# A change to a kernel

A Trainium2 kernel in raw Bass. Each change is traced through the code before it is run; then its result is given, and at the end why.

## The inputs

From the reference program:

~~~python
kernel_name = 'mk_xattn_seq_d4_seqx_r4_0c6d8c'
~~~

The reference program's inputs, by name, type and shape:

~~~text
x: float32 [2, 1024, 256]
ctx_1024: float32 [2, 77, 256]
mask_1xS2_bf0: bool [1, 77]
L0_xattn_norm1_scale: float32 [256]
L0_xattn_norm2_scale: float32 [256]
L0_xattn_Wq: float32 [256, 256]
L0_xattn_bq: float32 [256]
L0_xattn_Wk: float32 [256, 256]
L0_xattn_bk: float32 [256]
L0_xattn_Wv: float32 [256, 256]
L0_xattn_bv: float32 [256]
L0_xattn_Wz: float32 [256, 256]
L0_xattn_bz: float32 [256]
L0_xattn_Wgz: float32 [256, 256]
L0_xattn_bgz: float32 [256]
L0_xattn_Wgh: float32 [256, 256]
L0_xattn_bgh: float32 [256]
L0_xattn_Wg1: float32 [256, 64]
L0_xattn_bg1: float32 [64]
L0_xattn_Wg2: float32 [64, 256]
L0_xattn_bg2: float32 [256]
L0_xattn_Wgc1: float32 [256, 64]
L0_xattn_bgc1: float32 [64]
L0_xattn_Wgc2: float32 [64, 256]
L0_xattn_bgc2: float32 [256]
L0_xattn_Awq: float32 [256, 256]
L0_xattn_abq: float32 [256]
L0_xattn_Awk: float32 [256, 256]
L0_xattn_abk: float32 [256]
L0_xattn_Awv: float32 [256, 256]
L0_xattn_abv: float32 [256]
L0_xattn_Awo: float32 [256, 256]
L0_xattn_abo: float32 [256]
L0_xattn_Wf1: float32 [256, 1024]
L0_xattn_bf1: float32 [1024]
L0_xattn_Wf2: float32 [1024, 256]
L0_xattn_bf2: float32 [256]
L1_xattn_norm1_w: float32 [256]
L1_xattn_norm1_b: float32 [256]
L1_xattn_norm2_w: float32 [256]
L1_xattn_norm2_b: float32 [256]
L1_xattn_norm3_w: float32 [256]
L1_xattn_norm3_b: float32 [256]
L1_xattn_gamma1: float32 [256]
L1_xattn_gamma2: float32 [256]
L1_xattn_fc1_w: float32 [4, 256]
L1_xattn_fc1_b: float32 [4]
L1_xattn_fc2_w: float32 [256, 4]
L1_xattn_fc2_b: float32 [256]
L2_xattn_Wq: float32 [256, 256]
L2_xattn_bq: float32 [256]
L2_xattn_Wk: float32 [256, 256]
L2_xattn_bk: float32 [256]
L2_xattn_Wv: float32 [256, 256]
L2_xattn_bv: float32 [256]
L2_xattn_Wo: float32 [256, 256]
L2_xattn_ln_gamma: float32 [256]
L2_xattn_ln_beta: float32 [256]
L3_xattn_m_norm_w: float32 [256]
L3_xattn_in_proj_w: float32 [256, 1288]
L3_xattn_conv_w: float32 [768, 4]
L3_xattn_conv_b: float32 [768]
L3_xattn_dt_bias: float32 [8]
L3_xattn_A_log: float32 [8]
L3_xattn_D_skip: float32 [8]
L3_xattn_gnorm_w: float32 [512]
L3_xattn_out_proj_w: float32 [512, 256]
L3_xattn_ca_ln_w: float32 [256]
L3_xattn_ca_ln_b: float32 [256]
L3_xattn_Wq: float32 [256, 256]
L3_xattn_Wk: float32 [256, 256]
L3_xattn_Wv: float32 [256, 256]
L3_xattn_Wo: float32 [256, 256]
~~~

## The kernel

This version passes the check below. Parts that the changes do not touch are left out, as marked.

~~~python
from contextlib import ExitStack
import numpy as np
import concourse.bass as bass
from concourse import mybir
F32 = mybir.dt.float32
BF16 = mybir.dt.bfloat16
I32 = mybir.dt.int32
U8 = mybir.dt.uint8
ALU = mybir.AluOpType
ACT = mybir.ActivationFunctionType
AX = mybir.AxisListType
P = 128
B, S, D, M = 2, 1024, 256, 77
DC = D // P
T = 512
J = S // T
# ... lines 17 to 23 left out
SWEEPS_BF, SWEEPS_F = 2, 3
TOL = 2.0 ** -20
STEEP = 64.0
def layout():
    vec, at = {}, 0
# ... lines 29 to 31 left out
                    ("bq2", 2), ("bk2", 2), ("bv2", 2), ("lg2", 2), ("lb2", 2), ("mnw", 2), ("convw", 24),
                    ("convb", 6), ("dtb", 1), ("alog", 1), ("dskip", 4), ("gnw", 4), ("caw", 2), ("cab", 2)):
        vec[name] = (at, at + n)
        at += n
# ... lines 36 to 43 stand in the diff
    for name, n in (("Win", 2 * 1288), ("Wdt", 64), ("Wout", 1024), ("Wq3", 512), ("Wk3", 512), ("Wv3", 512), ("Wo3", 512)):
        mats[name] = (1, at1, at1 + n)
        at1 += n
    at2 = 0
    for name, n in (("Wq2", 512), ("Wk2", 512), ("Wv2", 512), ("Wo2", 512)):
        mats[name] = (2, at2, at2 + n)
        at2 += n
    return vec, at, mats, (at0, at1, at2)
CONST = {"ident": (0, 128), "mean": (128, 256), "last": (256, 384),
         "future": (396, 524), "ones": (524, 652), "steep": (390, 391), "eps6": (652, 653), "eps5": (653, 654), "neg": (660, 661), "sel": (661, 665), "half": (665, 667), "head": (667, 675), "row": (675, 678), "same": (678, 806), "copy": (806, 934), "pick": (934, 938), "unit": (938, 942), "later": (942, 943), "first": (943, 944)}
# ... lines 54 to 93 left out
def xattn_stack_kernel(nc, xT, ctxT, mask, maskc, vecs, m0, m1, m2, rows6, consts, outT):
    vcol, nvec, mats, sizes = layout()
    with ExitStack() as ctx:
        def sb(name, shape, dt=F32):
            return ctx.enter_context(nc.sbuf_tensor(name, shape, dt))
        sems = {}
        SHARED = (
            (("count", 1), ("q3b_mm", 1), ("sel_mm", J)),
            (("g_mm", B * J), ("xr_mm", 4 * J), ("o2_mm", 4 * J), ("y_mm3", 4 * J)),
# ... lines 103 to 120 stand in the diff
            (("us", 4), ("ra_ln", B), ("s71", 8)),
            (("ys", 4), ("ra_rt", B), ("yr0", 8)),
            (("p2", 18), ("ra_xn", B), ("yr1", 8)),
            (("mx4", B), ("y70", 8)),
# ... lines 125 to 141 left out
        before, home = {}, {}
# ... lines 143 to 154 left out
        def sem(name):
            name = home.get(name, name)
            if name not in sems:
                sems[name] = ctx.enter_context(nc.semaphore(name))
            return sems[name]
        def after(name, n):
            return sem(name), n + before.get(name, 0)
        X = sb("X", [P, DC, B, S])
# ... lines 163 to 165 left out
        WA = sb("WA", [P, sizes[0]])
        WB = sb("WB", [P, sizes[2]])
        KB = sb("KB", [P, B * S])
        VB = sb("VB", [P, B * 12 * P])
# ... lines 170 to 177 left out
        ps = ctx.enter_context(nc.psum_tensor("ps", [P, 8, 512], F32))
        def cn(name, rows=P):
            return CN[0:rows, CONST[name][0]:CONST[name][1]]
        def v(name, k=0):
            return VC[:, vcol[name][0] + k:vcol[name][0] + k + 1]
        def w(name, chunks):
            which, lo, hi = mats[name]
            return (WA, WA, WB)[which][:, lo:hi].rearrange("p (c n) -> p c n", c=chunks)
# ... lines 186 to 199 left out
        XN = c1.take(DC, B, S)
        H = c1.take(DC, B, J, T + 1)
        lower = c1.at
        Z = c1.take(DC, B, S)
        ZG = c1.take(DC, B, S)
        OPG = c1.take(DC, B, S)
        sweeps_at = c1.at
        UGB, GZB, AAB = ([c1.take(DC, T) for _ in range(B)] for _ in range(3))
        UG, GZ, AA = ([[a[:, mo, :] for mo in range(DC)] for a in both] for both in (UGB, GZB, AAB))
        HB = VB[:, 0:DC * B * J * (T + 2) // 2].bitcast(BF16).rearrange(
# ... lines 210 to 222 stand in the diff
        FLAG = sb("FLAG", [1, 4], I32)
        UX = sb("UX", [P, 4, DC, B])
        c1b = Carver(sweeps_at)
        SQ = [c1b.take(DC, T) for _ in range(B)]
# ... lines 227 to 231 left out
        c1c = Carver(DC * B * S)
# ... lines 233 to 236 left out
        QS = [c3.take(DC, T) for _ in range(B)]
# ... lines 238 to 321 left out
        WR, RR = (ef[1][:, k * T:(k + 1) * T] for k in range(2))
        WM, EEN = (VB[:, k * T:(k + 1) * T].rearrange("p (s n) -> p s n", s=SUB) for k in range(2))
        free = sizes[1]
        SQL = [WA[:, free + b * DC * T:free + (b + 1) * DC * T].rearrange("p (c t) -> p c t", c=DC) for b in range(B)]
# ... lines 326 to 333 stand in the diff
        MKC = sb("MKC", [P, 1], I32)
        ONE2 = sb("ONE2", [M, 2, 32])
        ONEP = {p: (CN[0:M, CONST["ones"][0]:CONST["ones"][0] + 32],) for p in ("a0", "a3")}
        ONEP["a2"] = (ONE2[:, 0, :], ONE2[:, 1, :])
        KEEP = sb("KEEP", [P, M])
        NEG3 = sb("NEG3", [P, HALF], BF16)
        ONESB = sb("ONESB", [P, P], BF16)
        class Chain:
# ... lines 342 to 344 left out
            def link(self, ins):
                self.n += 1
                ins.then_inc(self.sem, 1)
                self.eng.wait_ge(self.sem, self.j * self.PER + (self.base + self.n))
            def enter(self, j):
                self.base += self.n
                self.n, self.j = 0, j
            def turn(self):
                assert self.n < self.PER, self.n
                self.eng.sem_inc(self.sem, self.PER - self.n)
            def leave(self, trips):
                self.base += self.PER * trips
                self.n, self.j = 0, 0
        def mm(out, lhsT, rhs, first=True, last=True):
            return nc.tensor.matmul(out, lhsT, rhs, start=first, stop=last)
        def nk(j, per, k):
            return j * per + (k + 1)
# ... lines 362 to 372 left out
        def bank(b, k):
            return ps[:, 4 * b + k, :]
# ... lines 375 to 392 left out
        CHUNKS = {"a0": 0, "a2": 4 * J, "a3": 8 * J}
# ... lines 394 to 406 left out
        def norm_act(act, p, j, src, sq, eps, mean, xc=None, units=BS, at=bank, table=True):
# ... lines 408 to 413 left out
            for b in units:
                rt = RT_OF[p][b]
                act.wait_ge(*after("norm_ms", NORMS[p] + n2(j, b)))
                nc.scalar.activation(rt, at(b, 1), ACT.Ln, bias=cn(eps)).then_inc(sem("norm_ln"), 1)
                act.wait_ge(*after("norm_ln", NORMS[p] + n2(j, b)))
                nc.scalar.activation(rt, rt, ACT.Exp, scale=-0.5).then_inc(sem("norm_rt"), 1)
        def norm_dve(dve, p, j, src, rt, out, mean, xc=None, sq=None, units=BS, at=bank, between=None, then=None):
            if mean:
                for b in units:
                    nc.vector.tensor_tensor(sq[b][:, 0, :], src(b)[:, 0], src(b)[:, 1], ALU.add).then_inc(sem("norm_sum"), 1)
                for b in units:
                    dve.wait_ge(*after("norm_mean", CENTRED[p] + n2(j, b)))
                    nc.vector.tensor_tensor(xc[b], src(b), bc(at(b, 0), DC, 1), ALU.subtract).then_inc(sem("norm_xc"), 1)
# ... lines 427 to 458 left out
        def prep_dve(dve, p, bias):
            for g in range(2):
# ... lines 461 to 465 left out
                for k in range(PARTS[p]) if p != "a3" else ():
                    nc.vector.tensor_scalar(KF[:, k, g, :, :].rearrange("p b m -> p (b m)"), keys, v(bias, g),
# ... lines 468 to 470 left out
        def nset(p, j, i, b):
            return SETS[p] + nk(j, DC * PARTS[p] * B, i * B + b)
        def nchunk(p, j, g, b):
# ... lines 474 to 483 stand in the diff
                        pe.wait_ge(*after("att_mx", nset(p, j, i - 1, b)))
                    if i and not masked or p == "a0":
                        mm(bank(b, 0)[:, HALF:T], cn("ident"), CN[:, 0:T - HALF])
                    for r in range(4) if masked else ():
                        mm(bank(b, r)[:, 0:HALF], ONESB[32 * r:32 * r + 32, :], NEG3[32 * r:32 * r + 32, :], True, False)
                    for s in range(2) if PARTS[p] == 2 else ():
                        for r in range(4):
                            row = slice(32 * r, 32 * r + 32)
                            last = mm(bank(b, r)[:, 2 * s * M:2 * (s + 1) * M], qs[b][row, g, (2 * k + s) * P:(2 * k + s + 1) * P],
                                      KF[row, :, g, b, :])
                    for s in range(SUB) if PARTS[p] == 1 else ():
                        for r in range(4):
                            row = slice(32 * r, 32 * r + 32)
                            last = mm(bank(b, r)[:, s * M:(s + 1) * M], qs[b][row, g, s * P:(s + 1) * P], KF[row, k, g, b, :], not masked, s == SUB - 1 or not masked)
                    last.then_inc(sem("att_p1"), 1)
            for b in BS:
                pe.wait_ge(*after("att_mx", nset(p, j, len(sets) - 1, b)))
                for s in range(SUB):
                    last = nc.tensor.transpose(bank(b, 0)[:, s * P:(s + 1) * P], MXP[b][:, s, :], cn("ident"))
                last.then_inc(sem("att_mt"), 1)
        def attn_pe(pe, p, j, masked=False, qs=QS, ready=None, meanwhile=None, begun=False):
# ... lines 505 to 537 left out
        def attn_act(act, p, j, bias=0.0, table=True, meanwhile=None):
# ... lines 539 to 541 left out
            for g in range(DC):
                for k in range(PARTS[p]):
                    for b in BS:
                        act.wait_ge(*after("att_p2", nset(p, j, sets.index((g, k)), b)))
                        nc.scalar.activation(PTX[b][:, k], ps[0:M, 4 * b:4 * b + 4, :], ACT.Exp, bias=bias).then_inc(sem("att_ex"), 1)
                for b in BS:
                    act.wait_ge(*after("att_pv", nchunk(p, j, g, b)))
                    nc.scalar.activation(RTB[b], bank(b, 1), ACT.Ln).then_inc(sem("att_ln"), 1)
                    act.wait_ge(*after("att_ln", nchunk(p, j, g, b)))
# ... lines 551 to 559 stand in the diff
                                            ps[:, 4 * b:4 * b + 4, 0:HALF].rearrange("p r (s m) -> p r s m", m=M), AX.X, ALU.max, negate=True).then_inc(sem("att_mx"), 1)
            for b in BS:
                dve.wait_ge(*after("att_mt", nunit(p, j, b)))
                nc.vector.tensor_copy(MXT[b], bank(b, 0)).then_inc(sem("att_mc"), 1)
        def attn_dve(dve, p, j, meanwhile=None, first=None, then=None, begun=False):
            if not begun:
                maxima_dve(dve, p, j)
# ... lines 567 to 622 left out
        def xs(b, j):
            return X[:, :, b, tj(j)]
        @block.sync
        def _(sp):
            sp.dma_start(VC[:, :], vecs).then_inc(sem("ld_vec"), 16)
# ... lines 628 to 641 stand in the diff
            with sp.Fori(0, J) as j:
                for b in BS:
                    sp.wait_ge(*after("y", n2(j, b)))
                    sp.dma_start(outT[:, :, b, tj(j)], X[:, :, b, tj(j)]).then_inc(sem("st"), 16)
            sp.wait_ge(*after("st", 16 * B * J))
        @block.gpsimd
        def _(pool):
            nc.gpsimd.dma_start(X[:, :, :, :].rearrange("p c b s -> p (c b s)"), xT).then_inc(sem("ld_x"), 16)
            pool.wait_ge(*after("ld_vec", 16))
# ... lines 651 to 662 stand in the diff
                nc.gpsimd.tensor_tensor(pr, pr, bc(RS[:, q % B, q // B, 0:4], M, 2), ALU.mult).then_inc(sem("b1_pn"), 1)
            for q in BS:
                shares(q)
            pool.wait_ge(*after("x1", B * J))
            nc.gpsimd.memset(MX4.rearrange("p t n -> p (t n)"), 0.0).then_inc(sem("mz"), 1)
# ... lines 668 to 679 left out
            nc.gpsimd.memset(VB[:, 0:B * 1024], 0.0).then_inc(sem("mz"), 1)
            pool.wait_ge(*after("x3", 4 * J))
            for b in BS:
                nc.gpsimd.memset(STATE[b], 0.0).then_inc(sem("m0"), 1)
# ... lines 684 to 691 left out
            nc.gpsimd.memset(VB[:, 0:B * 1024], 0.0).then_inc(sem("mz"), 1)
        @block.tensor
        def _(pe):
# ... lines 695 to 722 left out
            for j in range(J):
# ... lines 724 to 761 left out
                for b in BS:
                    pe.wait_ge(*after("z", nk(j, 4, 2 * b + 1)))
# ... lines 764 to 769 left out
                for b in BS:
                    pe.wait_ge(*after("gg", n2(j, b)))
                    for k, (lo, mo, to) in enumerate(((0, 0, 3), (0, 1, 1), (64, 0, 0), (64, 1, 2))):
                        if k == 2:
                            pe.wait_ge(*after("zg", nk(j, 4, 2 * b + 1)))
                        mm(bank(b, to), WA[lo:lo + 64, mats["Wg2c"][1] + mo * P:mats["Wg2c"][1] + (mo + 1) * P], GG[b][lo:lo + 64, :]).then_inc(sem("gam_mm"), 1)
            pe.sem_inc(sem("hm"), 8)
            pe.wait_ge(*after("gam", 8 * J))
            def sweep(j, hin, wgt, between=None):
                for q in range(2 * B):
                    if q == B and between:
                        between()
                    jj, b = q // B, q % B
                    pe.wait_ge(*after("h", nk(j, 8, 2 * q + 1)))
                    if hin is HB and jj:
                        pe.wait_ge(*after("hstart", 1))
                    for mo in range(DC):
                        for c in range(DC):
                            last = mm(bank(b, 2 * jj + mo), wgt[:, c, mo * P:(mo + 1) * P], hin[:, c, b, jj, 0:T], c == 0, False)
                        last = mm(bank(b, 2 * jj + mo), cn("ident"), ZG[:, mo, b, jj * T:(jj + 1) * T], False, True)
                        last.then_inc(sem("hm"), 1)
            def memory():
# ... lines 792 to 803 left out
                values_pe(pe, "a0", w("Awv", 2))
                for m in range(DC):
                    for c in range(DC):
                        last = mm(ps[:, 7, m * D:(m + 1) * D], w("WqT", 2)[:, c, m * P:(m + 1) * P], w("Awq", 2)[:, c, :], c == 0, c == DC - 1)
                last.then_inc(sem("cq_mm"), 1)
                pe.wait_ge(*after("kv_kb", KEYS["a0"] + 2))
                pe.wait_ge(*after("kv_vs", LAYER["a0"] + 1))
                pe.wait_ge(*after("nf", 1))
                pe.wait_ge(*after("cq", 1))
# ... lines 813 to 830 stand in the diff
                    with pe.Fori(0, T) as t:
                        pe.wait_ge(*after("xh", t + jj * (T + 1)))
                        for mo in range(DC):
                            for c in range(DC):
# ... lines 835 to 841 stand in the diff
                for b in BS:
                    pe.wait_ge(*after("att_ctx", nchunk("a0", j, 1, b)))
                    for mo in range(DC):
                        for c in range(DC):
                            mm(bank(b, mo), feat(w("Awo", 2), c, mo), ST[b][:, c, :], c == 0, False)
                        for c in range(DC):
                            last = mm(bank(b, mo), feat(w("Wv", 2), c, mo), XN[:, c, b, tj(j)], False, c == DC - 1)
# ... lines 849 to 864 left out
            def mlp(j):
                items = MLP[j]
                for i in range(len(items) + 1):
                    for b in BS:
                        at = bank(b, i % 2)
                        if i >= 2 and i < len(items):
# ... lines 871 to 879 left out
                            else:
                                pe.wait_ge(*after("ff", nk(j, 16, 2 * read + b)))
# ... lines 882 to 892 left out
                        elif item is not None:
                            if item == 0:
                                pe.wait_ge(*after("norm_xn", NORMS["r2"] + n2(j, b)))
                                pe.wait_ge(*after("xr", n2(1, b)))
# ... lines 897 to 900 left out
                        if k in range(8):
                            pe.wait_ge(*after("ff", nk(j, 16, 2 * k + b)))
# ... lines 903 to 912 left out
            for b in BS:
                pe.wait_ge(*after("xr", n2(0, b)))
            spare(0, T)
            spare(0, 256)
# ... lines 917 to 922 stand in the diff
                spare(0, T)
            pe.wait_ge(*after("x1", B * J))
            for q in UNITS[B:]:
# ... lines 926 to 1193 left out
                    mm(ps[:, 7, :], cn("last"), RN[0]).then_inc(sem("een_mm"), 1)
# ... lines 1195 to 1255 left out
                        pe.wait_ge(sem("m0"), B)
# ... lines 1257 to 1305 left out
            pe.wait_ge(*after("att_q", CHUNKS["a3"] + 2 * B))
# ... lines 1307 to 1311 left out
            pe.wait_ge(*after("att_q", CHUNKS["a3"] + 4 * B))
# ... lines 1313 to 1316 left out
        def _(act):
            act.wait_ge(*after("ld_cn", 16))
            act.wait_ge(*after("ld_vec", 16))
            def squares1(q):
                b, span = part_of(q)
                nc.scalar.activation(SQR1[q], X[:, :, b, span], ACT.Square).then_inc(sem("norm_sq"), 1)
            def roots1(q):
                act.wait_ge(*after("norm_ms", NORMS["r1"] + q + 1))
                nc.scalar.activation(RTR1[q], ps[:, R1_BANK[q], :], ACT.Ln, bias=cn("eps6")).then_inc(sem("norm_ln"), 1)
                act.wait_ge(*after("norm_ln", NORMS["r1"] + q + 1))
                nc.scalar.activation(RTR1[q], RTR1[q], ACT.Exp, scale=-0.5).then_inc(sem("norm_rt"), 1)
# ... lines 1328 to 1343 left out
            nc.scalar.activation(GS, ps[:, 7, 0:P], ACT.Copy, scale=D ** -0.5).then_inc(sem("g6"), 1)
            act.wait_ge(*after("cn_ms", 1))
            nc.scalar.activation(CRT, ps[:, 5, 0:B * M], ACT.Ln, bias=cn("eps5")).then_inc(sem("cn_ln"), 1)
            act.wait_ge(*after("cn_ln", 1))
            nc.scalar.activation(CRT, CRT, ACT.Exp, scale=-0.5).then_inc(sem("cn_rt"), 1)
            for j in range(J):
                for b in BS:
                    for mo in range(DC):
                        act.wait_ge(*after("z_mm", nk(j, 4, 2 * b + mo)))
                        nc.scalar.activation(Z[:, mo, b, tj(j)], bank(b, 2 + mo), ACT.Identity, bias=v("bz", mo)).then_inc(sem("z"), 1)
                act.wait_ge(*after("wready", 1))
                for b in BS:
                    act.wait_ge(*after("g_mm", n2(j, b)))
                    nc.scalar.activation(GG[b], bank(b, 1), ACT.Gelu_apprx_tanh, bias=cb("gcb")).then_inc(sem("gg"), 1)
                for b in BS:
                    act.wait_ge(*after("z", nk(j, 4, 2 * b + 1)))
                    nc.scalar.activation(Z16[:, :, b, tj(j)], Z[:, :, b, tj(j)], ACT.Copy).then_inc(sem("z16"), 1)
                if j:
                    for b in BS:
                        act.wait_ge(*after("gclip", b + 1))
                        nc.scalar.activation(OPG[:, :, b, tj(0)], GB[b], ACT.Identity, bias=cn("ones")[:, 0:1]).then_inc(sem("opg"), 1)
                    act.wait_ge(*after("opg", B))
                act.wait_ge(*after("h", 8 + j * 4))
                for b in BS:
                    for mo in range(DC):
                        act.wait_ge(*after("zg", nk(j, 4, 2 * b + mo)))
                        nc.scalar.activation(U0[b][:, mo, :], ZG[:, mo, b, tj(j)], ACT.Sigmoid).then_inc(sem("g"), 1)
                for b in BS:
                    for k, (dst, bias, to) in enumerate(((GB[b][:, 0], v("bg2", 0), 3), (GB[b][:, 1], v("bg2", 1), 1),
                                                         (SQ[b][:, 0], v("bgc2", 0), 0), (SQ[b][:, 1], v("bgc2", 1), 2))):
                        act.wait_ge(*after("gam_mm", nk(j, 8, 4 * b + k)))
                        nc.scalar.activation(dst, bank(b, to), ACT.Sigmoid, bias=bias).then_inc(sem("gam"), 1)
            for b in BS:
                act.wait_ge(*after("o16", n2(1, b)))
                nc.scalar.activation(GB[b], GB[b], ACT.Relu, bias=CLIP[:, 0:1]).then_inc(sem("clip"), 1)
                act.wait_ge(*after("clip", 2 * b + 1))
                nc.scalar.activation(GB[b], GB[b], ACT.Relu, bias=CLIP[:, 1:2], scale=-1.0).then_inc(sem("clip"), 1)
                act.wait_ge(*after("clip", 2 * b + 2))
                nc.scalar.activation(OPG[:, :, b, tj(1)], GB[b], ACT.Identity, bias=CLIP[:, 2:3], scale=-1.0).then_inc(sem("opg"), 1)
            def gates(j, to=UG, between=None):
                for q in range(2 * B):
# ... lines 1385 to 1387 left out
                    for mo in range(DC):
                        act.wait_ge(*after("hm", nk(j, 8, 2 * q + mo)))
                        act.wait_ge(*after("h", nk(j, 8, 4 + 2 * q + mo)))
                        nc.scalar.activation(to[b][mo], bank(b, 2 * jj + mo), ACT.Sigmoid).then_inc(sem("g"), 1)
            def memory():
                prep_act(act, "a0")
                act.wait_ge(*after("cq_mm", 1))
                for k in range(DC):
                    ins = nc.scalar.activation(CQ[:, k, :], ps[:, 7, k * D:(k + 1) * D], ACT.Copy, scale=v("n1", k))
# ... lines 1397 to 1424 stand in the diff
                with act.Fori(0, S) as t:
                    act.wait_ge(*after("xu", t + 1))
                    nc.scalar.activation(UX[:, 0], UX[:, 0], ACT.Sigmoid).then_inc(sem("xg"), 1)
            act.wait_ge(*after("decided", 1))
            def queries(b):
                for mo in range(DC):
                    act.wait_ge(*after("q0_mm", nk(1, 4, 2 * b + mo)))
                    nc.scalar.activation(QS[b][:, mo, :], bank(b, 2 + mo), ACT.Identity, bias=cb("CQb", mo)).then_inc(sem("att_q"), 1)
            def squares(j, b):
                act.wait_ge(*after("xr", n2(j, b)))
                nc.scalar.activation(ST[b], xs(b, j), ACT.Square).then_inc(sem("norm_sq"), 1)
            def inverse_root(n, at, rt, eps):
                act.wait_ge(*after("norm_ms", n))
                nc.scalar.activation(rt, at, ACT.Ln, bias=cn(eps)).then_inc(sem("norm_ln"), 1)
                act.wait_ge(*after("norm_ln", n))
                nc.scalar.activation(rt, rt, ACT.Exp, scale=-0.5).then_inc(sem("norm_rt"), 1)
            def weighted(q):
                b, span = part_of(q)
                act.wait_ge(*after("norm_xn", NORMS["l1"] + q + 1))
                for c in range(DC):
                    nc.scalar.activation(X[:, c, b, span], XC1[q][:, c, :], ACT.Identity, bias=v("l1b2", c), scale=v("l1w2", c)).then_inc(sem("f"), 1)
# ... lines 1446 to 1452 left out
            def mlp(j):
                for i, item in enumerate(MLP[j]):
                    if item in ("square", "scores"):
                        nc.scalar.preload_act_table_set("natural_log_exp_and_others")
                    for b in BS:
# ... lines 1458 to 1466 left out
                        else:
                            act.wait_ge(*after("f1_mm", nk(j, 16, 2 * item + b)))
                            nc.scalar.activation(FH[b][item], bank(b, i % 2), ACT.Gelu_apprx_tanh, bias=v("bf1", item)).then_inc(sem("ff"), 1)
# ... lines 1470 to 1484 left out
            for q in UNITS[B:]:
                b, span = part_of(q)
                act.wait_ge(*after("norm_xn", NORMS["l1"] + q + 1))
                nc.scalar.activation(X[:, 0, b, span], XC1[q][:, 0, :], ACT.Identity, bias=v("l1b2", 0), scale=v("l1w2", 0)).then_inc(sem("f"), 1)
# ... lines 1489 to 1494 left out
            nc.scalar.activation(U5, ps[:, 0, :], ACT.Gelu, bias=v("fc1b")).then_inc(sem("h4"), 1)
# ... lines 1496 to 1498 left out
            nc.scalar.activation(VR, ps[:, 4, :], ACT.Ln, bias=cn("eps5")).then_inc(sem("v_ln"), 1)
            act.wait_ge(*after("v_ln", 1))
            nc.scalar.activation(VR, VR, ACT.Exp, scale=-0.5).then_inc(sem("v_r"), 1)
# ... lines 1502 to 1511 left out
            for q in UNITS[B:]:
                b, span = part_of(q)
                act.wait_ge(*after("rep_mm", B * J + q + 1))
                nc.scalar.activation(YSR[:, b, span], ps[:, 4 + q, :], ACT.Identity, bias=cn("row")[:, 2:3]).then_inc(sem("ys"), 1)
# ... lines 1516 to 1520 left out
            def den(n):
# ... lines 1522 to 1524 left out
                nc.scalar.activation(RD[n], RD[n], ACT.Exp, scale=-1.0).then_inc(sem("d_r"), 1)
# ... lines 1526 to 1535 left out
            def queries2(j):
                for b in BS:
                    for mo in range(DC):
                        act.wait_ge(*after("q2_mm", nk(j, 4, 2 * b + mo)))
                        if j == 0 and b and mo:
                            act.wait_ge(*after("x2_mm", 4 * B))
                        nc.scalar.activation(QS[b][:, mo, :], bank(b, 2 * j + mo), ACT.Identity, bias=v("bq2", mo)).then_inc(sem("att_q"), 1)
            def first_roots(g, b):
                for u in BS:
                    if g == 0 and b == 0:
                        act.wait_ge(*after("norm_ms", NORMS["x3"] + u + 1))
                        nc.scalar.activation(RT2[u], bank(0, 2 + u), ACT.Ln, bias=cn("eps5")).then_inc(sem("norm_ln"), 1)
                    elif g == 0:
                        act.wait_ge(*after("norm_ln", NORMS["x3"] + u + 1))
                        nc.scalar.activation(RT2[u], RT2[u], ACT.Exp, scale=-0.5).then_inc(sem("norm_rt"), 1)
                    elif b == 0:
                        act.wait_ge(*after("ra_ms", u + 1))
                        nc.scalar.activation(RTA[u], bank(0, 2 + u), ACT.Ln, bias=cn("eps5")).then_inc(sem("ra_ln"), 1)
                    else:
                        act.wait_ge(*after("ra_ln", u + 1))
                        nc.scalar.activation(RTA[u], RTA[u], ACT.Exp, scale=-0.5).then_inc(sem("ra_rt"), 1)
# ... lines 1557 to 1563 left out
            for piece, b, j, s in mamba_order():
# ... lines 1565 to 1604 left out
                    nc.scalar.activation(ETR, ETR, ACT.Ln, bias=cn("ones")[:, 0:1]).then_inc(sem("l1p"), 1)
# ... lines 1606 to 1657 left out
                elif piece == "out":
                    act.wait_ge(*after(of("y7", b), SUB * j + SUB))
                    nc.scalar.activation(EF[b], ZF[b], ACT.Square).then_inc(sem(of("sq", b)), 1)
                    if j and b == 0:
                        act.wait_ge(sem("l3_ms"), B)
                        for u in BS:
                            nc.scalar.activation(RTL[u], RTL[u], ACT.Ln, bias=cn("eps5")).then_inc(sem("l3_ln"), 1)
                        act.wait_ge(sem("l3_ln"), B)
                        for u in BS:
                            nc.scalar.activation(RTL[u], RTL[u], ACT.Exp, scale=-0.5).then_inc(sem("norm_rt"), 1)
                    act.wait_ge(*after(of("ms", b), j + 1))
                    nc.scalar.activation(RN[b], bank(b, 0), ACT.Ln, scale=1.0 / DI, bias=cn("eps5")).then_inc(sem(of("rl", b)), 1)
                    act.wait_ge(*after(of("rl", b), j + 1))
                    nc.scalar.activation(RN[b], RN[b], ACT.Exp, scale=-0.5).then_inc(sem(of("rr", b)), 1)
            def queries3(j, at):
                for b in BS:
                    for mo in range(DC):
                        act.wait_ge(*after("q3_mm", nk(j, 4, 2 * b + mo)))
                        nc.scalar.activation(QL[b][:, mo, :], at(b, mo), ACT.Identity, bias=cb("q3b", mo)).then_inc(sem("att_q"), 1)
            queries3(0, lambda b, mo: bank(0, 2 * (1 - b) + mo))
            attn_act(act, "a3", 0, cb("negm")[0:M])
            for b in BS:
                act.wait_ge(*after("norm_ms", NORMS["l3"] + B + b + 1))
                nc.scalar.activation(RTL[b], bank(0, 2 + b), ACT.Ln, bias=cn("eps5")).then_inc(sem("norm_ln"), 1)
                act.wait_ge(*after("norm_ln", NORMS["r3"] + B + b + 1))
                nc.scalar.activation(RTL[b], RTL[b], ACT.Exp, scale=-0.5).then_inc(sem("norm_rt"), 1)
# ... lines 1684 to 1686 left out
        def _(dve):
# ... lines 1688 to 1695 left out
            TT(CXC, CX[:, :, :], bc(ps[:, 4, 0:B * M], DC, 1), ALU.subtract).then_inc(sem("cn_xc"), 1)
# ... lines 1697 to 1699 left out
            def normed1(q):
                b, span = part_of(q)
                dve.wait_ge(*after("norm_rt", NORMS["r1"] + q + 1))
                TT(XN[:, :, b, span], X[:, :, b, span], bc(RTR1[q], DC, 1), ALU.mult).then_inc(sem("norm_xn"), 1)
# ... lines 1704 to 1709 left out
            TS(F6C, R6[:, 0, :], TOT6[:, 1:2], None, ALU.subtract).then_inc(sem("f6"), 1)
# ... lines 1711 to 1717 left out
            for k in range(2):
                TS(w("Wz", 2)[:, k, :], w("Wz", 2)[:, k, :], v("n1", k), None, ALU.mult).then_inc(sem("wz"), 1)
# ... lines 1720 to 1727 left out
            STT(out=G6, in0=ps[:, 6, 0:P], scalar=1.0 / D, in1=cn("same"), op0=ALU.mult, op1=ALU.mult).then_inc(sem("g6"), 1)
# ... lines 1729 to 1740 left out
            for c in range(DC):
                TS(NXS[:, c, :], CXC[:, c, :], D ** -0.5, None, ALU.mult).then_inc(sem("nxs"), 1)
# ... lines 1743 to 1746 left out
                ins = nc.vector.tensor_copy(WGB[:, k, :], w("Wgh", 2)[:, k, :])
# ... lines 1748 to 1750 left out
            for j in range(J):
                for b in BS:
                    for mo in range(DC):
                        dve.wait_ge(*after("zg_mm", nk(j, 4, 2 * b + mo)))
                        TS(ZG[:, mo, b, tj(j)], bank(b, 2 * mo), cb("zgb", mo), None, ALU.add).then_inc(sem("zg"), 1)
                for b in BS:
                    dve.wait_ge(*after("gam", nk(j, 8, 4 * b + 3)))
                    ch.link(TT(GB[b], GB[b], SQ[b], ALU.mult))
                    TS(O16[:, :, b, tj(j)], GB[b], 1.0, None, ALU.add).then_inc(sem("o16"), 1)
                for b in BS:
                    dve.wait_ge(*after("o16", n2(j, b)))
                    dve.wait_ge(*after("g", nk(j, 4, 2 * b + 1)))
# ... lines 1763 to 1773 left out
            def memory():
# ... lines 1775 to 1778 left out
                TS(NF[:, :, 0:4], ps[0:M, 2, T - 16:T].rearrange("p (b n) -> p b n", b=B)[:, :, 0:4], D ** 0.5, None, ALU.mult).then_inc(sem("nf"), 1)
            def sweep(j, dst, gate=lambda q: UGB[q % B], opg=OPG, z=Z, aa=AAB, gz=GZB, between=None):
                for q in range(2 * B + 1):
                    if q == 2 and between:
                        between()
                    if q >= 1:
                        jj, b = (q - 1) // B, (q - 1) % B
                        span = slice(1, T + 1)
                        dve.wait_ge(*after("hm", nk(j, 8, 2 * q - 1)))
                        if jj == 1:
                            nc.vector.tensor_copy(dst[:, :, b, 1, 0:1], dst[:, :, b, 0, T:T + 1])
                        half = slice(jj * T, (jj + 1) * T)
                        dve.wait_ge(*after("g", nk(j, 8, 2 * q - 1)))
                        TT(aa[b], opg[:, :, b, half], gate(q - 1), ALU.subtract)
                        ch.link(TT(gz[b], gate(q - 1), z[:, :, b, half], ALU.mult))
                        for mo in range(DC):
                            first = dst[:, mo, b, 0, T * jj:T * jj + 1]
                            nc.vector.tensor_tensor_scan(dst[:, mo, b, jj, span], aa[b][:, mo, :], gz[b][:, mo, :],
                                                         first, ALU.mult, ALU.add).then_inc(sem("h"), 1)
            for n in range(1, SWEEPS_BF):
                sweep(n, HB, lambda q: UG16[q % B], O16, Z16, AA16, GZ16, memory)
# ... lines 1800 to 1821 stand in the diff
                cx = Chain(dve, "exact_step")
                for jj in range(J):
                    if jj:
                        nc.vector.tensor_copy(H[:, :, :, jj, 0:1], H[:, :, :, jj - 1, T:T + 1]).then_inc(sem("xh"), 1)
                        dve.wait_ge(*after("xh", jj * (T + 1)))
                    with dve.Fori(0, T) as t:
                        cx.enter(t)
                        at, now = bass.ds(t, 1), bass.ds(t + jj * T, 1)
                        dve.wait_ge(*after("xm", t + (jj * T + 1)))
                        TT(UX[:, 0], ps[:, 7, 0:2 * B].rearrange("p (c b) -> p c b", c=DC), ZG[:, :, :, now].rearrange("p c b s -> p c (b s)"), ALU.add).then_inc(sem("xu"), 1)
                        dve.wait_ge(*after("xg", t + (jj * T + 1)))
                        TT(UX[:, 1], UX[:, 0], Z[:, :, :, now].rearrange("p c b s -> p c (b s)"), ALU.mult)
                        cx.link(TT(UX[:, 2], OPG[:, :, :, now].rearrange("p c b s -> p c (b s)"), UX[:, 0], ALU.subtract))
                        cx.link(TT(UX[:, 3], UX[:, 2], H[:, :, :, jj, at].rearrange("p c b s -> p c (b s)"), ALU.mult))
                        TT(H[:, :, :, jj, bass.ds(t + 1, 1)].rearrange("p c b s -> p c (b s)"), UX[:, 3], UX[:, 1], ALU.add).then_inc(sem("xh"), 1)
                        cx.turn()
# ... lines 1838 to 1844 stand in the diff
                        xd = X[:, mo, b, tj(j)]
                        dve.wait_ge(*after("xr_mm", nk(j, 4, 2 * b + mo)))
                        ch.link(STT(out=xd, in0=bank(b, mo), scalar=cb("xob", mo), in1=xd, op0=ALU.add, op1=ALU.add))
                        ins = TT(xd, xd, H[:, mo, b, j, 1:T + 1], ALU.add)
                    ins.then_inc(sem("xr"), 1)
                for b in BS:
# ... lines 1851 to 1856 stand in the diff
            def mlp_added(j):
                for b in BS:
                    dve.wait_ge(*after("f2_mm", n2(j, b)))
                    for mo in range(DC):
                        xd = X[:, mo, b, tj(j)]
                        ins = STT(out=xd, in0=bank(b, 2 + mo), scalar=v("bf2", mo), in1=xd, op0=ALU.add, op1=ALU.add)
                    ins.then_inc(sem("x1"), 1)
            def weighted1(q):
                b, span = part_of(q)
                dve.wait_ge(*after("norm_xn", NORMS["l1"] + q + 1))
                TS(X[:, 1, b, span], XC1[q][:, 1, :], v("l1w2", 1), v("l1b2", 1), ALU.mult, ALU.add).then_inc(sem("fd"), 1)
# ... lines 1868 to 1898 left out
            ch.link(nc.vector.tensor_copy(ONESB[:, :], cn("ones")))
            TS(KEEP[:, :], KEEP[:, :], -1.0, 1.0, ALU.mult, ALU.add)
            dve.wait_ge(*after("h4", 1))
# ... lines 1902 to 1931 left out
            def maxima1(t):
                at = 4 + 2 * (t % 2)
                dve.wait_ge(*after("p1", t + 5))
                nc.vector.tensor_reduce(MN[:, 1, t:t + 1], ps[:, at:at + 2, :].rearrange("p k n -> p (k n)"), AX.X, ALU.max, negate=True).then_inc(sem("mn"), 1)
            def turned(b):
                dve.wait_ge(*after("mn", 8 * b + 4))
                if b == 0:
                    dve.wait_ge(*after("mz", 2))
# ... lines 1940 to 1982 left out
            dve.wait_ge(*after("mz", 3))
            def added2(j):
                for b in BS:
                    for mo in range(DC):
                        xd = X[:, mo, b, tj(j)]
                        dve.wait_ge(*after("o2_mm", nk(j, 4, 2 * b + mo)))
                        STT(out=xd, in0=bank(b, mo), scalar=cb("xb2", mo), in1=xd, op0=ALU.add, op1=ALU.add).then_inc(sem("o2"), 1)
                dve.wait_ge(*after("o2", nk(j, 4, 3)))
            def weighted2(j):
                for b in BS:
                    dve.wait_ge(*after("norm_xn", NORMS["x3"] + n2(j, b)))
                    for c in range(DC):
                        TS(X[:, c, b, tj(j)], XC[b][:, c, :], v("lg2", c), v("lb2", c), ALU.mult, ALU.add).then_inc(sem("x3"), 1)
# ... lines 1996 to 2102 left out
                        ins = nc.vector.tensor_tensor_scan(LR[:, at], cn("ones"), LAM[:, at], 0.0, ALU.mult, ALU.add)
# ... lines 2104 to 2168 left out
def kernel(**inputs):
# ... lines 2170 to 2173 left out
    vcol, nvec, mats, sizes = layout()
# ... lines 2175 to 2241 left out
~~~

## The check

Each version is built for the chip and then run in the instruction-level simulator with its race detector on. The run must end, and the outputs must be finite and agree with the reference within bounds. A version can fail by a data race, a semaphore race, a deadlock, NaN or inf, wrong values, a read of memory that it has not written, or a refusal by the build. The simulator fills memory that was never written with NaN and refuses most reads of bytes that still belong to an earlier tile.

## Change 1, to the kernel above

~~~diff
--- before.py
+++ after.py
@@ -36,8 +36,8 @@
     mats = {}
     at0 = 0
     for name, n in (("Awk", 512), ("Awv", 512), ("WqT", 512), ("Awq", 512), ("WkT", 512), ("Wgc1", 128),
-                    ("WzT", 512), ("Wg1", 128), ("Wz", 512), ("Wgz", 512), ("Wg2c", 256), ("Wgh", 512),
-                    ("Wv", 512), ("Awo", 512), ("Wf1", 2048), ("Wf2", 2048)):
+                    ("WzT", 512), ("Wg1", 128), ("Wgz", 512), ("Wg2c", 256), ("Wgh", 512),
+                    ("Wv", 512), ("Awo", 512), ("Wz", 512), ("Wf1", 2048), ("Wf2", 2048)):
         mats[name] = (0, at0, at0 + n)
         at0 += n
     at1 = 0
@@ -103,18 +103,18 @@
             (("z_mm", 4 * J), ("q0_mm", 4 * J), ("q2_mm", 4 * J), ("q3_mm", 4 * J)),
             (("zg_mm", 4 * J), ("f1_mm", 16 * J), ("in_mm0", 10 * J)),
             (("gam_mm", 8 * J), ("f2_mm", B * J), ("in_mm1", 10 * J)),
-            (("hm", 8 * (SWEEPS_BF + SWEEPS_F + 2)), ("xt_mm0", 8)),
+            (("hm", 8 * (SWEEPS_BF + SWEEPS_F + 1)), ("xt_mm0", 8)),
             (("pw", 3), ("hstart", 1), ("xt_mm1", 8)),
             (("gg", B * J), ("bt0", 8)),
             (("gam", 8 * J), ("ff", 16 * J), ("bt1", 8)),
-            (("g", 8 * (SWEEPS_BF + SWEEPS_F + 2)), ("dme0", 8)),
+            (("g", 8 * (SWEEPS_BF + SWEEPS_F + 1)), ("dme0", 8)),
             (("z", 4 * J), ("dme1", 8)),
             (("zg", 4 * J), ("ldt", 1), ("dtx0", 8)),
-            (("okc", 8), ("dtx1", 8)),
-            (("dd", 8), ("dm0", 8)),
+            (("okc", 4), ("dtx1", 8)),
+            (("dd", 3), ("dm0", 8)),
             (("xr", B * J), ("dtr", 1), ("dm1", 8)),
             (("wf1", 2), ("wx0", 8)),
-            (("ad", 8), ("iev0", 10 * J)),
+            (("ad", 4), ("iev0", 10 * J)),
             (("p1", 12), ("g7_mm0", 8)),
             (("rep_mm", 8), ("ra_sqs", B), ("g7_mm1", 8)),
             (("mn", 12), ("ra_ms", B), ("s70", 8)),
@@ -210,13 +210,18 @@
             "p (c b j s) -> p c b j s", c=DC, b=B, j=J)
         WGB = KB[:, 0:DC * D // 2].bitcast(BF16).rearrange(
             "p (c n) -> p c n", c=DC)
-        LASTGB = [a.rearrange("p (c t) -> p c t", c=DC) for a in [VB[:, q * DC * T:(q + 1) * DC * T] for q in range(3)] + [KB[:, DC * T:2 * DC * T]]]
-        LASTG = [LASTGB[k // DC][:, k % DC, :] for k in range(8)]
+        def delta(q):
+            at = (VB[:, 2 * DC * T:3 * DC * T], KB[:, DC * T:2 * DC * T])[q // B]
+            return at[:, q % B * (DC * T // 2):(q % B + 1) * (DC * T // 2)].bitcast(BF16).rearrange("p (c t) -> p c t", c=DC)
+        DH = [delta(q) for q in range(2 * B)]
         def narrow(a):
             return a[:, 0, :].bitcast(BF16).rearrange("p (c t) -> p c t", c=DC)
         UG16, GZ16, AA16 = ([narrow(a) for a in both] for both in (UGB, GZB, AAB))
         Z16, O16 = (WA[:, mats[name][1]:mats[name][2]].bitcast(BF16).rearrange("p (c b s) -> p c b s", c=DC, b=B) for name in ("Wf1", "Wf2"))
-        OKC = sb("OKC", [P, 8])
+        h4 = mats["Wz"][1]
+        H4 = WA[:, h4:h4 + DC * B * J * (T + 1)].rearrange("p (c b j s) -> p c b j s", c=DC, b=B, j=J)
+        assert h4 + DC * B * J * (T + 1) <= sizes[0]
+        OKC = sb("OKC", [P, 4])
         CLIP = sb("CLIP", [P, 3])
         LO, HI = 1e-6, 1.0 - 1e-6
         TOT = sb("TOT", [1, 4])
@@ -326,8 +331,7 @@
         RTL = [WA[:, free + (B * DC + b) * T:free + (B * DC + b + 1) * T] for b in range(B)]
         assert free + (B * DC + B) * T <= sizes[0]
         XL = [KB[:, b * DC * T:(b + 1) * DC * T].rearrange("p (c t) -> p c t", c=DC) for b in range(B)]
-        QS0 = AAB
-        QL = [WB[:, b * DC * T:(b + 1) * DC * T].rearrange("p (c t) -> p c t", c=DC) for b in range(B)]
+        QS0 = QL = [WB[:, b * DC * T:(b + 1) * DC * T].rearrange("p (c t) -> p c t", c=DC) for b in range(B)]
         BX = [VB[:, 2 * T * (j + 1):2 * T * (j + 2)].bitcast(BF16).rearrange("p (h t) -> p h t", h=4) for j in range(J)]
         TOT6 = sb("TOT6", [P, 2])
         MKU = sb("MKU", [P, -(-M // 4)], I32)
@@ -474,10 +478,12 @@
             return CHUNKS[p] + nk(j, DC * B, g * B + b)
         def nunit(p, j, b):
             return LAYER[p] * B * J + n2(j, b)
-        def maxima_pe(pe, p, j, masked=False, qs=QS):
+        def maxima_pe(pe, p, j, masked=False, qs=QS, second=None):
             sets = key_sets(p)
             for i, (g, k) in enumerate(sets):
                 for b in BS:
+                    if second and (i, b) == (1, 0):
+                        second()
                     if i == 0:
                         pe.wait_ge(*after("att_q", CHUNKS[p] + nk(j, 4, 2 * b + 1)))
                     else:
@@ -551,9 +557,11 @@
                     nc.scalar.activation(RTB[b], RTB[b], ACT.Exp, scale=-1.0).then_inc(sem("att_r"), 1)
                     if meanwhile:
                         meanwhile(g, b)
-        def maxima_dve(dve, p, j):
+        def maxima_dve(dve, p, j, second=None):
             for i, (g, k) in enumerate(key_sets(p)):
                 for b in BS:
+                    if second and (i, b) == (1, 1):
+                        second()
                     dve.wait_ge(*after("att_p1", nset(p, j, i, b)))
                     where = MXP[b].rearrange("p s (r n) -> p r s n", n=32)
                     nc.vector.tensor_reduce(where[:, :, :, i] if PARTS[p] == 1 else where[:, :, 2 * k:2 * k + 2, 2 * g:2 * g + 2],
@@ -628,14 +636,16 @@
             sp.dma_start(CN[:, :], consts[:, 0:NCONST]).then_inc(sem("ld_cn"), 16)
             sp.dma_start(CX[:, :, :].rearrange("p c n -> p (c n)"), ctxT).then_inc(sem("ld_cx"), 16)
             sp.dma_start(R6.rearrange("p a n -> p (a n)"), rows6).then_inc(sem("ld_r6"), 16)
-            a, z_ = mats["WqT"][1], mats["Awo"][2]
+            a, z_ = mats["WqT"][1], mats["Wz"][2]
             sp.dma_start(WA[:, a:z_], m0[:, a:z_]).then_inc(sem("ld_w0"), 16)
             sp.dma_start(WA[:, 0:a], m0[:, 0:a]).then_inc(sem("ld_kv0"), 16)
             sp.dma_start(MKC[:, :], maskc).then_inc(sem("ld_mask"), 16)
             sp.dma_start(MKU[:, :], mask.broadcast_to([P, -(-M // 4)])).then_inc(sem("ld_mask"), 16)
-            sp.wait_ge(*after("h", 8 * (SWEEPS_BF + 1)))
+            sp.wait_ge(*after("dd", 2 * B - 1))
+            sp.wait_ge(*after("dl", 1))
+            sp.dma_start(WA[:, z_:sizes[0]], m0[:, z_:sizes[0]]).then_inc(sem("ld_ffn"), 16)
+            sp.wait_ge(*after("xr", B))
             sp.dma_start(WB[:, :], m2).then_inc(sem("ld_w12"), 16)
-            sp.dma_start(WA[:, z_:sizes[0]], m0[:, z_:sizes[0]]).then_inc(sem("ld_ffn"), 16)
             sp.wait_ge(*after("x1", B * J))
             sp.dma_start(WA[:, 0:sizes[1]], m1).then_inc(sem("ld_w3"), 16)
             sp.dma_start(sel, consts[:, NCONST:]).then_inc(sem("ld_sel"), 16)
@@ -651,12 +661,15 @@
             pool.wait_ge(*after("ld_w0", 16))
             for k in range(2):
                 nc.gpsimd.tensor_scalar(w("Wv", 2)[:, k, :], w("Wv", 2)[:, k, :], v("n1", k), 0.1, ALU.mult, ALU.mult).then_inc(sem("wv"), 1)
+            pool.wait_ge(*after("h", 8 * (SWEEPS_BF + 2)))
+            nc.gpsimd.memset(VB[:, 0:B * 1024], 0.0).then_inc(sem("mz"), 1)
+            for q in range(2 * B - 1):
+                pool.wait_ge(*after("h", 8 * (SWEEPS_BF + SWEEPS_F + 1) + DC * (q + 1)))
+                now, then = (a[:, :, q % B, q // B, 1:T + 1] for a in (H, H4))
+                nc.gpsimd.tensor_tensor(DH[q], now, then, ALU.subtract).then_inc(sem("dd"), 1)
             pool.wait_ge(*after("ld_ffn", 16))
-            pool.wait_ge(*after("h", 8 * (SWEEPS_BF + SWEEPS_F + 2)))
             for c in range(DC):
                 nc.gpsimd.tensor_scalar(w("Wf1", 2)[:, c, :], w("Wf1", 2)[:, c, :], v("n2", c), None, ALU.mult).then_inc(sem("wf1"), 1)
-            pool.wait_ge(*after("dd", 8))
-            nc.gpsimd.memset(VB[:, 0:B * 1024], 0.0).then_inc(sem("mz"), 1)
             def shares(q):
                 pool.wait_ge(*after("b1_ri", q + 1))
                 pr = PR[q % B][q // B][:, 0:4, 0:M]
@@ -813,18 +826,31 @@
             for n in range(1, SWEEPS_BF):
                 sweep(n, HB, WGB, memory if n == 1 else None)
             sweep(SWEEPS_BF, HB, WGB)
-            with pe.Fori(0, SWEEPS_F) as j:
+            with pe.Fori(0, SWEEPS_F - 1) as j:
                 sweep(j + (SWEEPS_BF + 1), H, w("Wgh", 2))
-            sweep(SWEEPS_BF + SWEEPS_F + 1, H, w("Wgh", 2))
-            pe.wait_ge(*after("g", 8 * (SWEEPS_BF + SWEEPS_F + 1) + 4))
+            sweep(SWEEPS_BF + SWEEPS_F, H4, w("Wgh", 2))
+            def counted():
+                pe.wait_ge(*after("okc", 2 * B))
+                mm(ps[0:1, 7, T - 8:T - 4], cn("ones")[:, 0:1], OKC[:, :]).then_inc(sem("count"), 1)
             def queries(j):
                 lin_pe(pe, "q0_mm", j, CQ, lambda b, c: XN[:, c, b, tj(j)], (2 * j, 2 * j + 1))
+            def moved(q):
+                pe.wait_ge(*after("dd", q + 1) if q < 2 * B - 1 else after("dl", 1))
+                for mo in range(DC):
+                    for c in range(DC):
+                        last = mm(bank(q % B, 2 - 2 * (q // B) + mo), WGB[:, c, mo * P:(mo + 1) * P], DH[q][:, c, :], c == 0, c == DC - 1)
+                last.then_inc(sem("dh_mm"), 1)
+            pe.wait_ge(*after("g", 8 * (SWEEPS_BF + SWEEPS_F) + 4))
             queries(0)
-            pe.wait_ge(*after("okc", 8))
-            mm(ps[0:1, 7, 0:8], cn("ones")[:, 0:1], OKC[:, :]).then_inc(sem("count"), 1)
-            pe.wait_ge(*after("flag", 1))
+            pe.wait_ge(*after("g", 8 * (SWEEPS_BF + SWEEPS_F + 1)))
+            moved(0)
+            moved(1)
+            pe.wait_ge(*after("att_q", CHUNKS["a0"] + 2 * B))
+            moved(2)
+            moved(3)
             pe.wait_ge(*after("kv_kb", KEYS["a0"] + 2))
-            maxima_pe(pe, "a0", 0, qs=QS0)
+            pe.wait_ge(*after("ad", 2 * B))
+            maxima_pe(pe, "a0", 0, qs=QS0, second=counted)
             need = pe.value_load(FLAG[0:1, 0:1], min_val=0, max_val=1)
             with pe.If(need == 1):
                 for jj in range(J):
@@ -835,7 +861,6 @@
                                 last = mm(ps[:, 7, mo * B:(mo + 1) * B], feat(w("Wgh", 2), c, mo), H[:, c, :, jj, bass.ds(t, 1)].rearrange("p b s -> p (b s)"), c == 0, c == DC - 1)
                         last.then_inc(sem("xm"), 1)
             pe.wait_ge(*after("decided", 1))
-            pe.wait_ge(*after("ld_ffn", 16))
             pe.wait_ge(*after("kv_vs", LAYER["a0"] + 1))
             def attention0(j):
                 attn_pe(pe, "a0", j, qs=(QS0, QS)[j], begun=j == 0)
@@ -917,6 +942,7 @@
             for b in BS:
                 pe.wait_ge(*after("norm_ln", NORMS["r2"] + b + 1))
             attention0(1)
+            pe.wait_ge(*after("ld_ffn", 16))
             mlp(0)
             mlp(1)
             for n in range(2):
@@ -1397,28 +1423,23 @@
                 ins.then_inc(sem("cq"), 1)
             for n in range(1, SWEEPS_BF):
                 gates(n, [[a[:, mo, :] for mo in range(DC)] for a in UG16], memory)
-            with act.Fori(0, SWEEPS_F) as j:
+            with act.Fori(0, SWEEPS_F + 1) as j:
                 gates(j + SWEEPS_BF)
-            for k in range(8):
-                act.wait_ge(*after("hm", nk(SWEEPS_BF + SWEEPS_F, 8, k)))
-                nc.scalar.activation(LASTG[k], bank(k // 2 % B, 2 * (k // 4) + k % 2), ACT.Sigmoid).then_inc(sem("g"), 1)
-            for k in range(9):
-                if k < 8:
-                    act.wait_ge(*after("hm", nk(SWEEPS_BF + SWEEPS_F + 1, 8, k)))
-                    if k >= 4:
-                        act.wait_ge(*after("okc", k - 3))
-                    nc.scalar.activation(UG[k // 2 % B][k % 2], bank(k // 2 % B, 2 * (k // 4) + k % 2), ACT.Sigmoid).then_inc(sem("g"), 1)
-                if k >= 1:
-                    change = UG[(k - 1) // 2 % B][(k - 1) % 2]
-                    act.wait_ge(*after("dd", k))
-                    nc.scalar.activation(change, change, ACT.Abs).then_inc(sem("ad"), 1)
-                    act.wait_ge(*after("ad", k))
-                    nc.scalar.activation(change, change, ACT.Sigmoid, bias=cn("steep"), scale=-STEEP / TOL,
-                                         accum_out=OKC[:, k - 1:k]).then_inc(sem("okc"), 1)
+            def moved(q):
+                act.wait_ge(*after("dh_mm", q + 1))
+                change = (UGB[0], GZB[0], AAB[0], UGB[1])[q]
+                at = 4 * (q % B) + 2 - 2 * (q // B)
+                act.wait_ge(*after("h", 8 * (SWEEPS_BF + SWEEPS_F + 1) + (8 if q == 2 * B - 1 else 6)))
+                nc.scalar.activation(change, ps[:, at:at + 2, :], ACT.Abs).then_inc(sem("ad"), 1)
+                act.wait_ge(*after("ad", q + 1))
+                nc.scalar.activation(change, change, ACT.Sigmoid, bias=cn("steep"), scale=-STEEP / (4.0 * TOL),
+                                     accum_out=OKC[:, q:q + 1]).then_inc(sem("okc"), 1)
             for b in BS:
                 for mo in range(DC):
                     act.wait_ge(*after("q0_mm", 2 * b + mo + 1))
                     nc.scalar.activation(QS0[b][:, mo, :], bank(b, mo), ACT.Identity, bias=cb("CQb", mo)).then_inc(sem("att_q"), 1)
+            for q in range(2 * B):
+                moved(q)
             act.wait_ge(*after("flag", 1))
             need = act.value_load(FLAG[0:1, 0:1], min_val=0, max_val=1)
             with act.If(need == 1):
@@ -1800,22 +1821,21 @@
             dve.wait_ge(*after("opg", B * J))
             ch.link(nc.vector.memset(H[:, :, :, 0, 0:1], 0.0))
             sweep(SWEEPS_BF, H)
-            with dve.Fori(0, SWEEPS_F - 1) as j:
-                ch.enter(j)
-                sweep(j + (SWEEPS_BF + 1), H)
-                ch.turn()
-            ch.leave(SWEEPS_F - 1)
-            sweep(SWEEPS_BF + SWEEPS_F, H, lambda q: LASTGB[q])
-            for k in range(8):
-                change = UG[k // 2 % B][k % 2]
-                dve.wait_ge(*after("g", nk(SWEEPS_BF + SWEEPS_F + 1, 8, k)))
-                TT(change, change, LASTG[k], ALU.subtract).then_inc(sem("dd"), 1)
-            dve.wait_ge(*after("count", 1))
-            ch.link(nc.vector.tensor_reduce(TOT[:, 0:1], ps[0:1, 7, 0:8], AX.X, ALU.add))
-            ch.link(nc.vector.tensor_scalar(TOT[:, 1:2], TOT[:, 0:1], float(D * B * S) - 0.5, None, ALU.is_ge))
-            nc.vector.tensor_scalar(FLAG[:, 0:1], TOT[:, 1:2], -1.0, 1.0, ALU.mult, ALU.add).then_inc(sem("flag"), 1)
+            ch.link(nc.vector.memset(H4[:, :, :, 0, 0:1], 0.0))
+            for n in range(1, SWEEPS_F - 1):
+                sweep(SWEEPS_BF + n, H)
+            sweep(SWEEPS_BF + SWEEPS_F - 1, H4)
+            sweep(SWEEPS_BF + SWEEPS_F, H)
+            q = 2 * B - 1
+            dve.wait_ge(*after("h", 8 * (SWEEPS_BF + SWEEPS_F + 2)))
+            TT(DH[q], H[:, :, q % B, q // B, 1:T + 1], H4[:, :, q % B, q // B, 1:T + 1], ALU.subtract).then_inc(sem("dl"), 1)
             dve.wait_ge(*after("mz", 1))
-            maxima_dve(dve, "a0", 0)
+            def counted():
+                dve.wait_ge(*after("count", 1))
+                ch.link(nc.vector.tensor_reduce(TOT[:, 0:1], ps[0:1, 7, T - 8:T - 4], AX.X, ALU.add))
+                ch.link(nc.vector.tensor_scalar(TOT[:, 1:2], TOT[:, 0:1], float(D * B * S) - 0.5, None, ALU.is_ge))
+                nc.vector.tensor_scalar(FLAG[:, 0:1], TOT[:, 1:2], -1.0, 1.0, ALU.mult, ALU.add).then_inc(sem("flag"), 1)
+            maxima_dve(dve, "a0", 0, counted)
             dve.wait_ge(*after("flag", 1))
             need = dve.value_load(FLAG[0:1, 0:1], min_val=0, max_val=1)
             with dve.If(need == 1):
@@ -1838,7 +1858,6 @@
                     cx.leave(T)
                     dve.wait_ge(*after("xh", jj * (T + 1) + T))
             dve.sem_inc(sem("decided"), 1)
-            dve.wait_ge(*after("wf1", 2))
             def added0(j):
                 for b in BS:
                     for mo in range(DC):
@@ -1851,6 +1870,8 @@
                     dve.wait_ge(*after("norm_sq", NORMS["r2"] + n2(j, b)))
                     TT(ST[b][:, 0], ST[b][:, 0], ST[b][:, 1], ALU.add).then_inc(sem("norm_sqs"), 1)
             def normed0(j):
+                if j == 0:
+                    dve.wait_ge(*after("wf1", 2))
                 for b in BS:
                     dve.wait_ge(*after("norm_rt", NORMS["r2"] + n2(j, b)))
                     TT(XCM[j][b], xs(b, j), bc(RTB[b], DC, 1), ALU.mult).then_inc(sem("norm_xn"), 1)
~~~

### Trace

1. The diff, in order.
- Layout: Wz moves behind Awo.
- Shared semaphores: hm and g hold one sweep less; okc 4, dd 3, ad 4.
- LASTG is replaced by DH (bf16, in VB and KB). H4 is added in WA, and OKC becomes [P, 4].
- QS0 moves from AAB to WB, equal to QL.
- `maxima_pe` and `maxima_dve` gain a `second` hook.
- SP: z_ becomes the end of Wz. The ffn load waits on dd and dl, and the WB load waits on xr.
- Pool: an early VB memset, three subtractions into DH, then the Wf1 scaling.
- PE: sweep 5 reads H4, `moved` and `counted` are added, and the flag wait goes. The ld_ffn wait moves to before `mlp(0)`.
- ACT: four looped gates, then `moved` into Abs and Sigmoid.
- DVE: unrolled sweeps with an H4 target, dl, and `counted`; the wf1 wait moves into `normed0`.

2. Layout. Before Wz stand 512·5+128+512+128+512+256+512+512+512 = 5632 columns. Wz is 5632..6144, Wf1 ..8192, Wf2 ..10240. H4 takes 2·2·2·513 = 4104 columns, so 5632..9736, and the assert holds. The first load covers WqT..6144, so Wz is still loaded; the ffn load covers 6144..10240. The host packing is left out.

3. Does H4 hit live data? It covers Wz, Z16 and part of O16. Z16 and O16 are read in the first pass and in DVE sweep 1 only. H4 is first written by the memset after DVE sweep 2, on the same engine and behind many chained waits. Wz feeds the z matmuls, which are complete before the sweeps. Column 0 of half 0 is memset, column 0 of half 1 is copied by `sweep`, and the rest comes from the scans. Every byte PE sweep 5 reads is written.

4. Sweep numbering. The h count is 16 after the first pass (`"h", 8 + j * 4`), then DVE sweep j ends at 8(j+2): 24, 32, 40, 48, 56. PE sweep j waits for 8j+2q+2. PE: 1 and 2 on HB, 3 and 4 on H, 5 on H4. DVE: 1 into HB, 2 and 3 into H, 4 into H4, 5 into H. Each PE sweep reads what DVE sweep j-1 wrote. hm: 8+5·8 = 48, and the table gives 8·6 = 48. g: 8+8+4·8 = 48, also equal. ACT gates run 1, then 2..5.

5. Chain `ch` loses enter/turn/leave. `link` keeps base+n running at trace time with j = 0, so the waits match the increments.

6. Pool. The memset of VB 0..2048 waits for h ≥ 32, the end of DVE sweep 2. PE sweep 2, the last reader of HB, precedes that through hm. DH[0..1] sit at VB 2048..3072, outside the memset; HB's tail to 2056 is dead by then. The subtraction for q waits for 48+2(q+1): 50, 52, 54, exactly the scans of half q in sweep 5. Pool touches only SBUF. H4's side was finished by 48.

7. DH[2], DH[3] take KB 1024..1536 and 1536..2048; WGB is KB 0..256 and untouched by them. DH[3] is written by DVE after h 56 with dl. `moved(3)` waits for dl, the others for dd 1, 2, 3, so all four are covered.

8. PE banks. `queries(0)` writes banks 0, 1, 4, 5 after g ≥ 44, when gates 5 have drained them for q = 0, 1. After g ≥ 48, `moved(0)` uses 2, 3 and `moved(1)` uses 6, 7. After att_q ≥ 4 the queries are evacuated and `moved(2)` uses 0, 1, `moved(3)` 4, 5. ACT reads at = 2, 6, 0, 4, the same pairs. `maxima_pe` is held by ad ≥ 4, so all four pairs are drained.

9. ACT scratch. UGB[0], GZB[0] and AAB[0] are last used by DVE in half q = 2, complete at 54; UGB[1] at 56. The waits are 54 for q < 3 and 56 for q = 3. Each Abs to Sigmoid pair is closed by ad q+1.

10. Count: 4 columns × 128 partitions × 1024 = 524288 = D·B·S, so the threshold still fits. The sigmoid slope is at most 1/4, which matches 4·TOL on the pre-activation. A set flag only takes the exact path.

11. `counted`. PE order: sets (0,0), (0,1), counted, (1,0). DVE order: (0,0), (0,1), (1,0), counted, (1,1). PE counted needs okc 4, which needs dh_mm 4, dd, dl and h, all earlier. DVE counted needs count, issued before (1,0). No cycle.

12. Does the count survive in bank 7? It lies at columns 504..508, partition 0. Scores use 0..HALF; with `[:, s*M:(s+1)*M]` for four s, that is 308. The ident filler writes only bank(b,0), that is banks 0 and 4. Bytes are disjoint. A `start` clears bits, not data.

13. Is bank 7 shared in time? PE counted waits for okc, not for att_mx of (0,1), so nothing orders it against the DVE reduction over banks 4..7. PE set (1,1) waits only for att_mx of (0,1), while DVE may still read the count. The Trainium skill's PSUM page says two engines on one bank and quadrant collide even on disjoint columns. By estimate, PE counted comes about 1 µs after ad 4 while DVE reduces banks 0..3 (1232 elements, 1.3 µs). Set (1,1) is written during DVE's (1,0) reduction, and the count is read after that. An actual overlap looks unlikely, but nothing printed orders it. It stays open, depending on whether the detector goes by bank or by bytes.

14. The flag wait PE lost. PE ends `maxima_pe` waiting for att_mx of the last set, whose DVE reduction follows the FLAG write in DVE's FIFO. Passing code leans on the same relation: the copy into `dst[..., 1, 0:1]` has no increment and PE reads it after the scan's h. ACT and DVE keep explicit flag waits.

15. Loads. ld_ffn waits for dd 3 and dl 1; PE's H4 reads ended before hm 48, which DVE saw. WB waits for xr 2: the j = 0 attention, the only reader of QS0, is finished. Attention 1 uses QS. Wf1 is scaled after ld_ffn; DVE waits for wf1 before norm_xn, which PE's mlp item 0 waits for. PE waits for ld_ffn before Wf2. The operands of `spare` are left out.

16. New semaphores dh_mm and dl get their own slots; the total is not printed.

17. Weighing. Counts, banks and lifetimes close. The riskiest new access is the count in bank 7 at 504..508: `T - 8:T - 4` closes it by bytes, not by bank. A pass is the likelier result, with a bank conflict (B) as the main alternative.

Verdict before the run: it passes the check (chance of passing: 66 in 100).

### Result

The version failed with a data race.

~~~text
PsumBankConflict: PSUM bank conflict (core 0): DVE READ(ps) and the earlier PE WRITE(ps) both use PSUM bank 7, partitions 0-31, and nothing orders them: the earlier instruction is PE instruction #290 and engine DVE is only synchronized with PE instructions through #289.
Prior Instruction I-540 :  PE Matmult wait:S[okc_dtx1]>=4 out=[dt.float32@ps_set+4088:[[4096, 1], [1, 4]]] in=[dt.float32@OKC_set:[[4, 128], [1, 4]], dt.float32@CN_set+524:[[944, 128], [1, 1]]] start_tensor_calc=True stop_tensor_calc=True tile_size=(128, 32) tile_position=(0, 0)  update:S[count_q3b_mm_sel_mm]++1
Current Instruction I-4618 : DVE TensorReduce wait:S[att_p1]>=2 out=[dt.float32@VB_set+1024:[[3072, 128], [32, 4], [128, 4]]] in=[dt.float32@ps_set+2048:[[4096, 128], [512, 4], [77, 4], [1, 77]]] op=AluOpType.max axis=AxisListType.X negate=True  update:S[att_mx]++1
~~~

## Trying a fix

Step 13 found it: PE matmul #290, `counted`, writes bank 7 unordered against the DVE reduction behind `att_p1` >= 2. A repair must hold the count until `att_mx` of (0,1), and hold set (1,1) until DVE has read the count; a `flag` wait supplies that.

~~~diff
--- before.py
+++ after.py
@@ -483,10 +483,10 @@
             for i, (g, k) in enumerate(sets):
                 for b in BS:
-                    if second and (i, b) == (1, 0):
-                        second()
                     if i == 0:
                         pe.wait_ge(*after("att_q", CHUNKS[p] + nk(j, 4, 2 * b + 1)))
                     else:
                         pe.wait_ge(*after("att_mx", nset(p, j, i - 1, b)))
+                    if second and (i, b) == (1, 1):
+                        second()
                     if i and not masked or p == "a0":
                         mm(bank(b, 0)[:, HALF:T], cn("ident"), CN[:, 0:T - HALF])
@@ -833,4 +833,5 @@
                 pe.wait_ge(*after("okc", 2 * B))
                 mm(ps[0:1, 7, T - 8:T - 4], cn("ones")[:, 0:1], OKC[:, :]).then_inc(sem("count"), 1)
+                pe.wait_ge(*after("flag", 1))
             def queries(j):
                 lin_pe(pe, "q0_mm", j, CQ, lambda b, c: XN[:, c, b, tj(j)], (2 * j, 2 * j + 1))
~~~

The count now follows the (0,1) reduction, and set (1,1) follows the linked read of the count, so both bank 7 pairs are ordered. No cycle arises: DVE reaches `counted` after (1,0), which PE issues before the count. PE also gets an explicit wait before it loads FLAG. No semaphore count or space changes. The remaining risk is a later fault in the relocated buffers or left-out lines that the first error hid. Chance of passing: 68 in 100.

The patched version passed the check.

The run confirms that ordering the bank 7 accesses clears the check; the patched version was not run on a chip. No run tested the two hunks apart. "A repair must" is too strong in both halves: the count could instead stand before the (0,1) score matmuls, whose `att_p1` that reduction awaits, and DVE's `second()` could follow its `att_p1` wait for (1,1), with no `flag` wait in PE before that set. The patch cures the fault, but gives up set (1,1) beside the (1,0) reduction and restores part of PE's removed `flag` wait.

## Why change 1 failed

The check and the Trainium skill's PSUM page both go by bank and quadrant, so disjoint columns give no protection without an order. The passing kernel also counted in bank 7. There, `pe.wait_ge(*after("flag", 1))` held every score matmul until DVE had read the count.

On a chip, an actual overlap raises `PSUM_COLLISION` and can corrupt the data read. Whether it occurs depends on timing (not run).

The trace in hindsight. Step 13 found the exact pair, then estimated that an overlap "looks unlikely" and left open "whether the detector goes by bank or by bytes". The same step had quoted the rule that disjoint columns of one bank and quadrant still collide. A race needs only a missing order, and the printed waits, `okc` on one side and `att_p1` on the other, showed it. Step 17 again said that the columns close the access "by bytes, not by bank", yet it called a pass the likelier result.

Step 13's second pair, DVE's count read from bank 7 beside PE set (1,1), is likewise unordered by the printed waits of the failing version. The patched version orders it with the `flag` wait. That wait also covers the FLAG read of step 14, so the run does not show whether DVE queue order alone would have been enough there. Step 12 is right about bytes and beside the point for collisions.

To carry over. When a PSUM access is moved beside the work of another engine, list the banks that every possibly concurrent access touches, and demand an order between different engines per bank and quadrant. Neither disjoint columns nor a timing estimate supplies that order.
